# A change to a kernel

A Trainium2 kernel in Tile for eight cores. Each change is traced through the code before it is run; then its result is given, and at the end why.

## The reference

~~~python
import numpy as np
import jax
import jax.numpy as jnp
def _softmax(x, axis=-1):
    return jax.nn.softmax(x, axis=axis)
def _gelu(x):
    return jax.nn.gelu(x, approximate=True)
def _silu(x):
    return jax.nn.silu(x)
def _sigmoid(x):
    return jax.nn.sigmoid(x)
def _layernorm(x, axis=-1, eps=1e-05):
    m = jnp.mean(x, axis=axis, keepdims=True)
    v = jnp.var(x, axis=axis, keepdims=True)
    return (x - m) / jnp.sqrt(v + eps)
def _scatter_add(tgt, idx, src, axis=0):
    return tgt.at[idx].add(src)
def _segment_sum(src, seg, n):
    return jax.ops.segment_sum(src, seg, n)
kernel_name = 'mk_seq_postln_d1_jaxref_r4_740e70'
def setup_float32(seed: int=0):
    np.random.seed(seed)
    _w = jnp.asarray
    def _L0_attn_setup():
        import jax, jax.numpy as jnp
        import numpy as np
        import math
        N, S, E, H = (4, 1024, 256, 16)
        D = E // H
        key = jax.random.key(0)
        ks = jax.random.split(key, 9)
        w = 1.0 / math.sqrt(E)
        mk = lambda k, shape: jax.random.normal(k, shape, jnp.float32) * w
        return {'x': jax.random.normal(ks[0], (N, S, E), jnp.float32), 'Wq': mk(ks[1], (E, E)), 'bq': mk(ks[2], (E,)), 'Wk': mk(ks[3], (E, E)), 'bk': mk(ks[4], (E,)), 'Wv': mk(ks[5], (E, E)), 'bv': mk(ks[6], (E,)), 'Wo': mk(ks[7], (E, E)), 'bo': mk(ks[8], (E,))}
    _L0_attn_in = _L0_attn_setup()
    def _L0_ffn_setup():
        import jax, jax.numpy as jnp
        import numpy as np
        DIM = 256
        def _reference_tuple_inner(x, W_r, W_k, W_v, mu_r, mu_k):
            B, T, C = x.shape
            x_prev = jnp.concatenate([jnp.zeros((B, 1, C), x.dtype), x[:, :-1, :]], axis=1)
            xr = mu_r * x + (1.0 - mu_r) * x_prev
            xk = mu_k * x + (1.0 - mu_k) * x_prev
            r = jax.nn.sigmoid(jnp.einsum('btc,dc->btd', xr, W_r))
            k = jnp.einsum('btc,dc->btd', xk, W_k)
            k_act = jnp.square(jax.nn.relu(k))
            out = r * jnp.einsum('btc,dc->btd', k_act, W_v)
            new_state = x[:, -1, :]
            return (out, new_state)
        key = jax.random.key(0)
        ks = jax.random.split(key, 6)
        B, T, C = (8, 512, DIM)
        x = jax.random.normal(ks[0], (B, T, C), dtype=jnp.float32)
        s = 1.0 / np.sqrt(C)
        W_r = jax.random.uniform(ks[1], (C, C), jnp.float32, -s, s)
        W_k = jax.random.uniform(ks[2], (C, C), jnp.float32, -s, s)
        W_v = jax.random.uniform(ks[3], (C, C), jnp.float32, -s, s)
        mu_r = jax.random.uniform(ks[4], (C,), jnp.float32)
        mu_k = jax.random.uniform(ks[5], (C,), jnp.float32)
        return {'x': x, 'W_r': W_r, 'W_k': W_k, 'W_v': W_v, 'mu_r': mu_r, 'mu_k': mu_k}
    _L0_ffn_in = _L0_ffn_setup()
    _d = {'L0_attn_x': _L0_attn_in['x'], 'L0_attn_Wq': _L0_attn_in['Wq'], 'L0_attn_bq': _L0_attn_in['bq'], 'L0_attn_Wk': _L0_attn_in['Wk'], 'L0_attn_bk': _L0_attn_in['bk'], 'L0_attn_Wv': _L0_attn_in['Wv'], 'L0_attn_bv': _L0_attn_in['bv'], 'L0_attn_Wo': _L0_attn_in['Wo'], 'L0_attn_bo': _L0_attn_in['bo'], 'L0_ffn_W_r': _L0_ffn_in['W_r'], 'L0_ffn_W_k': _L0_ffn_in['W_k'], 'L0_ffn_W_v': _L0_ffn_in['W_v'], 'L0_ffn_mu_r': _L0_ffn_in['mu_r'], 'L0_ffn_mu_k': _L0_ffn_in['mu_k']}
    _x0 = _d['L0_attn_x']
    _d['L0_attn_x'] = jax.random.normal(jax.random.fold_in(jax.random.key(0), 1), (4, 2048, 256), dtype=_x0.dtype)
    del _x0
    return _d
def reference_float32(L0_attn_x, L0_attn_Wq, L0_attn_bq, L0_attn_Wk, L0_attn_bk, L0_attn_Wv, L0_attn_bv, L0_attn_Wo, L0_attn_bo, L0_ffn_W_r, L0_ffn_W_k, L0_ffn_W_v, L0_ffn_mu_r, L0_ffn_mu_k):
    def _L0_attn_ref(x, Wq, bq, Wk, bk, Wv, bv, Wo, bo):
        import jax, jax.numpy as jnp
        import numpy as np
        import math
        N, S, E, H = (4, 1024, 256, 16)
        D = E // H
        n, s, e = x.shape
        h, d = (H, D)
        scale = 1.0 / math.sqrt(d)
        def proj(W, b):
            y = jnp.einsum('nse,fe->nsf', x, W) + b
            return y.reshape(n, s, h, d).transpose(0, 2, 1, 3)
        Q = proj(Wq, bq)
        K = proj(Wk, bk)
        V = proj(Wv, bv)
        scores = jnp.einsum('nqhd,nkhd->nhqk', Q, K) * scale
        attn = jax.nn.softmax(scores, axis=-1)
        out = jnp.einsum('nhql,nlhd->nqhd', attn, V)
        out = out.reshape(n, s, e)
        return jnp.einsum('nse,fe->nsf', out, Wo) + bo
    def _L0_ffn_ref(x, W_r, W_k, W_v, mu_r, mu_k):
        import jax, jax.numpy as jnp
        import numpy as np
        DIM = 256
        def _reference_tuple_inner(x, W_r, W_k, W_v, mu_r, mu_k):
            B, T, C = x.shape
            x_prev = jnp.concatenate([jnp.zeros((B, 1, C), x.dtype), x[:, :-1, :]], axis=1)
            xr = mu_r * x + (1.0 - mu_r) * x_prev
            xk = mu_k * x + (1.0 - mu_k) * x_prev
            r = jax.nn.sigmoid(jnp.einsum('btc,dc->btd', xr, W_r))
            k = jnp.einsum('btc,dc->btd', xk, W_k)
            k_act = jnp.square(jax.nn.relu(k))
            out = r * jnp.einsum('btc,dc->btd', k_act, W_v)
            new_state = x[:, -1, :]
            return (out, new_state)
        return _reference_tuple_inner(x, W_r, W_k, W_v, mu_r, mu_k)[0]
    x = L0_attn_x
    x = _layernorm(x + _L0_attn_ref(x, L0_attn_Wq, L0_attn_bq, L0_attn_Wk, L0_attn_bk, L0_attn_Wv, L0_attn_bv, L0_attn_Wo, L0_attn_bo), axis=-1)
    x = _layernorm(x + _L0_ffn_ref(x, L0_ffn_W_r, L0_ffn_W_k, L0_ffn_W_v, L0_ffn_mu_r, L0_ffn_mu_k), axis=-1)
    return x
_drawn_inputs = setup_float32
def setup_float32(seed=0):
    import zlib
    import numpy as np
    out = dict(_drawn_inputs(seed))
    spreads = {}
    factors = {'L0_attn_bq': 3.104, 'L0_attn_bk': 3.17, 'L0_ffn_W_r': 3.186, 'L0_ffn_mu_r': 6.419}
    for name, (base, spread) in spreads.items():
        noise = np.random.default_rng([zlib.crc32(name.encode()), seed]).standard_normal(out[name].shape)
        drawn = base * np.exp(spread * noise) if base else spread * noise
        out[name] = jnp.asarray(drawn.astype(out[name].dtype))
    for name, factor in factors.items():
        out[name] = (out[name] * factor).astype(out[name].dtype)
    return out
def setup_inputs():
    return {k: jnp.asarray(v).astype(jnp.bfloat16) for k, v in setup_float32(0).items()}
def reference(**inputs):
    out = reference_float32(**{k: v.astype(jnp.float32) for k, v in inputs.items()})
    return jax.tree.map(lambda v: v.astype(jnp.bfloat16), out)
~~~

## The kernel

This version passes the check below.

~~~python
import numpy as np
import concourse.bass as bass
from concourse import mybir
from concourse.masks import make_identity
BF = mybir.dt.bfloat16
F32 = mybir.dt.float32
ACTF = mybir.ActivationFunctionType
ALU = mybir.AluOpType
AX = mybir.AxisListType
CORES = [list(range(8))]
def input_shard_spec():
    return {"L0_attn_x": (("core_a", "core_b"), None, None)}
def kernel(tc, ins, outs):
    nc = tc.nc
    out = outs[0]
    x = ins["L0_attn_x"]
    pid = nc.partition_id()
    half = pid % 2
    partner = (pid // 2) * 2 + (1 - half)
    from contextlib import ExitStack
    with ExitStack() as st:
        cst = st.enter_context(tc.sbuf_pool(name="cst", bufs=1))
        wk = st.enter_context(tc.sbuf_pool(name="wk", bufs=2))
        ps_m = st.enter_context(tc.psum_pool(name="ps_m", bufs=4))
        ps_s = st.enter_context(tc.psum_pool(name="ps_s", bufs=2))
        ps_o = st.enter_context(tc.psum_pool(name="ps_o", bufs=2))
        def misc(shape, dt=F32):
            return ps_m.tile(shape, dt, tag="m", name="m")
        xg = cst.tile([128, 8, 256], BF, name="xg")
        xsrc = x[0, bass.ds(half * 1024, 1024), :].rearrange("(i s t) e -> s i t e", s=2, t=8)
        for s in range(2):
            for q in range(2):
                eng = (nc.sync, nc.gpsimd)[q]
                eng.dma_start(out=xg[64 * s:64 * s + 64, 4 * q:4 * q + 4, :], in_=xsrc[s, :, 4 * q:4 * q + 4, :])
        W = {}
        for i, nm in enumerate(["attn_Wq", "attn_Wk", "attn_Wv", "attn_Wo", "ffn_W_k", "ffn_W_r", "ffn_W_v"]):
            t = cst.tile([128, 2, 256], BF, name=nm)
            (nc.scalar if i < 3 else nc.sync).dma_start(
                out=t[:], in_=ins["L0_" + nm][:, :].rearrange("(c p) e -> p c e", p=128))
            W[nm] = t
        brow = cst.tile([1, 4, 256], BF, name="brow")
        for i, nm in enumerate(["attn_bq", "attn_bk", "attn_bv", "attn_bo"]):
            nc.scalar.dma_start(out=brow[0:1, i, :], in_=ins["L0_" + nm][:].unsqueeze(0))
        def colvec(nm):
            t = cst.tile([128, 2], BF, name=nm + "c")
            nc.scalar.dma_start(out=t[:], in_=ins["L0_" + nm][:].rearrange("(c p) -> p c", p=128))
            return t
        mu_r = colvec("ffn_mu_r")
        mu_k = colvec("ffn_mu_k")
        mask = cst.tile([128, 8], F32, name="mask")
        mtab = nc.inline_tensor(np.kron(np.eye(8), np.ones((16, 1))).astype(np.float32), name="mtab")
        nc.scalar.dma_start(out=mask[:], in_=mtab[:, :])
        xres = cst.tile([128, 8, 256], BF, name="xres")
        rsrc = x[0, :, :].rearrange("(h i) e -> i h e", h=16)
        for m in range(8):
            for i in range(8):
                pass
            (nc.sync if m % 2 else nc.gpsimd).dma_start(
                out=xres[:, m, :], in_=rsrc[bass.ds(half * 64 + 8 * m, 8), :, :])
        ident = cst.tile([128, 128], BF, name="ident")
        make_identity(nc, ident[:])
        ones = cst.tile([1, 128], BF, name="ones")
        nc.gpsimd.memset(ones[:], 1.0)
        mhalf = cst.tile([128, 2], F32, name="mhalf")
        nc.gpsimd.memset(mhalf[:], -0.5)
        rr = [0]
        def evac(dst, src, eng=None):
            if eng is None:
                eng = rr[0] % 2
                rr[0] += 1
            if eng == 0:
                nc.scalar.activation(dst, src, ACTF.Copy)
            else:
                nc.vector.tensor_copy(dst, src)
        wqk = cst.tile([128, 2, 2, 256], BF, name="wqk")
        wv = cst.tile([128, 2, 16, 16], BF, name="wv")
        xT = cst.tile([128, 2, 8, 128], BF, name="xT")
        xTv = cst.tile([128, 2, 8, 2, 64], BF, name="xTv")
        def wtrans(w, sel=None):
            p = misc([128, 2, 256], BF)
            for ec in range(2):
                for fc in range(2):
                    src = w[:, fc, ec * 128:(ec + 1) * 128] if sel is None else sel(w[:, fc, :], ec)
                    nc.tensor.transpose(p[:, ec, fc * 128:(fc + 1) * 128], src, ident[:])
            return p
        evac(wqk[:, :, 0, :], wtrans(W["attn_Wq"])[:])
        evac(wqk[:, :, 1, :], wtrans(W["attn_Wk"])[:])
        evac(wv[:].rearrange("p c d h -> p c h d"), wtrans(W["attn_Wv"])[:].rearrange("p c (h d) -> p c h d", d=16))
        bvp = cst.tile([1, 256], BF, name="bvp")
        nc.vector.tensor_copy(bvp[:].rearrange("p (d h) -> p h d", h=16), brow[:, 2, :].rearrange("p (h d) -> p h d", d=16))
        for q in range(4):
            p = misc([128, 2, 2, 128], BF)
            for ec in range(2):
                for t in range(2):
                    nc.tensor.transpose(p[:, ec, t, :], xg[:, 2 * q + t, ec * 128:(ec + 1) * 128], ident[:])
            evac(xT[:, :, 2 * q:2 * q + 2, :], p[:], 0)
            evac(xTv[:, :, 2 * q:2 * q + 2].rearrange("p c s b i -> p c b s i"),
                 p[:].rearrange("p c b (s i) -> p c b s i", s=2), 1)
        QKtok = cst.tile([128, 32, 8, 16], BF, name="QKtok")
        Vtok = cst.tile([128, 16, 8, 16], BF, name="Vtok")
        for sl in range(8):
            p = misc([128, 512])
            nc.tensor.matmul(p[:], lhsT=ones[:], rhs=brow[:, 0:2, :].rearrange("p a f -> p (a f)"), start=True, stop=False)
            for ec in range(2):
                nc.tensor.matmul(p[:], lhsT=xT[:, ec, sl, :], rhs=wqk[:, ec].rearrange("p a f -> p (a f)"),
                                 start=False, stop=ec == 1)
            evac(QKtok[:, :, sl, :], p[:].rearrange("p (h d) -> p h d", d=16))
        for j in range(4):
            p = misc([128, 2, 256])
            for s in range(2):
                nc.tensor.matmul(p[:, s, :], lhsT=ones[:], rhs=bvp[:], start=True, stop=False)
                for ec in range(2):
                    nc.tensor.matmul(p[:, s, :], lhsT=xTv[:, ec, 2 * j + s].rearrange("p b i -> p (b i)"),
                                     rhs=wv[:, ec].rearrange("p a f -> p (a f)"), start=False, stop=ec == 1)
            evac(Vtok[:, :, 2 * j:2 * j + 2, :].rearrange("p d s h -> p s d h"), p[:].rearrange("p s (d h) -> p s d h", h=16))
        Qs = cst.tile([128, 64, 2, 16], BF, name="Qs")
        Ks = cst.tile([128, 64, 2, 16], BF, name="Ks")
        Vs = cst.tile([128, 2, 64, 16], BF, name="Vs")
        for k, dst in ((0, Qs), (1, Ks)):
            for g in range(2):
                p = misc([128, 8, 128], BF)
                for h in range(8):
                    nc.tensor.transpose(p[:, h, :], QKtok[:, 16 * k + 8 * g + h].rearrange("p s d -> p (s d)"), ident[:])
                evac(dst[:, :, :, 8 * g:8 * g + 8].rearrange("p i s h -> p h s i"), p[:].rearrange("p h (s i) -> p h s i", s=2))
        for g in range(2):
            p = misc([128, 8, 128], BF)
            for d in range(8):
                nc.tensor.transpose(p[:, d, :], Vtok[:, 8 * g + d].rearrange("p s h -> p (s h)"), ident[:])
            evac(Vs[:, :, :, 8 * g:8 * g + 8].rearrange("p b i d -> p d b i"), p[:].rearrange("p d (b i) -> p d b i", b=2))
        Qbd = cst.tile([128, 128, 128], BF, name="Qbd")
        Vbd = cst.tile([128, 2, 64, 128], BF, name="Vbd")
        for hf in (1, 0):
            for s in range(8):
                nc.vector.tensor_scalar(out=Qbd[:, 64 * hf:64 * hf + 64, 16 * s:16 * s + 16],
                                        in0=Qs[:].rearrange("p i s h -> p (i s) h")[:, 64 * hf:64 * hf + 64, :],
                                        scalar1=mask[:, s:s + 1], scalar2=None, op0=ALU.mult)
                nc.gpsimd.tensor_scalar(out=Vbd[:, :, 32 * hf:32 * hf + 32, 16 * s:16 * s + 16],
                                        in0=Vs[:, :, 32 * hf:32 * hf + 32, :],
                                        scalar1=mask[:, s:s + 1], scalar2=None, op0=ALU.mult)
        woT = cst.tile([128, 2, 256], BF, name="woT")
        wfv = cst.tile([128, 2, 256], BF, name="wfv")
        wf = {k: cst.tile([128, 2, 256], BF, name="wf" + k) for k in ("k1", "k2", "r1", "r2")}
        mu1 = cst.tile([128, 2, 2], F32, name="mu1")
        mu2 = cst.tile([128, 2, 2], F32, name="mu2")
        def late_weights():
            for i, m in enumerate((mu_k, mu_r)):
                nc.vector.tensor_copy(mu1[:, i, :], m[:])
                nc.vector.tensor_scalar(out=mu2[:, i, :], in0=m[:], scalar1=-1.0, scalar2=1.0, op0=ALU.mult, op1=ALU.add)
            wop = cst.tile([128, 2, 2, 4, 2, 16], BF, name="wop")
            for b in range(2):
                for s in range(2):
                    nc.vector.tensor_copy(wop[:, :, b, :, s, :], W["attn_Wo"][:].rearrange("p c (s j b d) -> p c s b j d", s=2, j=4, b=2)[:, :, s, b])
            evac(woT[:], wtrans(wop[:].rearrange("p c b j s d -> p c (b j s d)"))[:], 0)
            p = wtrans(W["ffn_W_v"])
            nc.scalar.activation(wfv[:], p[:], ACTF.Copy, scale=0.5)
            for i, (nm, a, b) in enumerate((("ffn_W_k", "k1", "k2"), ("ffn_W_r", "r1", "r2"))):
                p = wtrans(W[nm])
                for ec in range(2):
                    nc.scalar.activation(wf[a][:, ec], p[:, ec], ACTF.Copy, scale=mu1[:, i, ec:ec + 1])
                    nc.scalar.activation(wf[b][:, ec], p[:, ec], ACTF.Copy, scale=mu2[:, i, ec:ec + 1])
        x1 = cst.tile([128, 8, 256], BF, name="x1")
        x1T = cst.tile([128, 2, 65, 16], BF, name="x1T")
        def scores(c):
            S = ps_s.tile([128, 16, 2, 16], F32, tag="s", name="s")
            for il in range(16):
                for s in range(2):
                    n = 2 * (16 * c + il) + s
                    nc.tensor.matmul(S[:, il, s, :], lhsT=Qbd[:, n, :], rhs=Ks[:, 16 * c + il, s, :], start=True, stop=True)
            return S
        def softmax(S):
            g = S[:].rearrange("p i s k -> p (i s) k")
            mx = wk.tile([128, 32], F32, name="mx")
            nc.vector.tensor_reduce(out=mx[:], in_=g, axis=AX.X, op=ALU.max)
            dd = wk.tile([128, 32, 16], F32, name="dd")
            nc.vector.tensor_tensor(out=dd[:], in0=g, in1=mx[:].unsqueeze(2).to_broadcast([128, 32, 16]), op=ALU.subtract)
            e = wk.tile([128, 32, 16], BF, name="e")
            nc.scalar.activation(e[:], dd[:], ACTF.Exp, scale=0.25)
            l = wk.tile([128, 32], F32, name="l")
            nc.vector.tensor_reduce(out=l[:], in_=e[:], axis=AX.X, op=ALU.add)
            nc.vector.reciprocal(l[:], l[:])
            pn = wk.tile([128, 32, 16], BF, name="pn")
            nc.vector.tensor_tensor(out=pn[:], in0=e[:], in1=l[:].unsqueeze(2).to_broadcast([128, 32, 16]), op=ALU.mult)
            pT = wk.tile([128, 16, 2, 16], BF, name="pT")
            nc.vector.transpose(pT[:].rearrange("p a b c -> p (a b c)"), pn[:].rearrange("p a b -> p (a b)"))
            return pT
        def pv(c, pT):
            O = ps_o.tile([128, 2, 16, 16], F32, tag="o", name="o")
            for b in range(2):
                for il in range(16):
                    nc.tensor.matmul(O[:, b, il, :], lhsT=Vbd[:, b, 16 * c + il, :], rhs=pT[:, il, b, :], start=True, stop=True)
            ot = wk.tile([128, 2, 16, 16], BF, name="ot")
            nc.scalar.activation(ot[:], O[:], ACTF.Copy)
            return ot
        def stats(srcs):
            n = len(srcs)
            a = wk.tile([128, 2, 2], F32, name="bna", bufs=4)
            r = wk.tile([128, 2], F32, name="rstd", bufs=4)
            for t, y in enumerate(srcs):
                s = wk.tile([128, 6], F32, name="bns", bufs=4)
                nc.vector.bn_stats(s[:], y)
                nc.vector.bn_aggr(a[:, t, :], s[:])
            nc.vector.tensor_scalar(out=r[:, 0:n], in0=a[:, 0:n, 1], scalar1=1e-5, scalar2=None, op0=ALU.add)
            nc.gpsimd.tensor_tensor(out=r[:, 0:n], in0=r[:, 0:n], in1=mhalf[:, 0:n], op=ALU.pow)
            return a, r
        def first(c, ot):
            Y = misc([128, 2, 256])
            for t in range(2):
                m = 2 * c + t
                nc.tensor.matmul(Y[:, t, :], lhsT=ident[:], rhs=xres[:, m, :], start=True, stop=False)
                nc.tensor.matmul(Y[:, t, :], lhsT=ones[:], rhs=brow[:, 3, :], start=False, stop=False)
                for b in range(2):
                    nc.tensor.matmul(Y[:, t, :], lhsT=ot[:, b, 8 * t:8 * t + 8, :].rearrange("p i h -> p (i h)"), rhs=woT[:, b, :], start=False, stop=b == 1)
            a, r = stats([Y[:, t, :] for t in range(2)])
            for t in range(2):
                nc.vector.tensor_scalar(out=x1[:, 2 * c + t, :], in0=Y[:, t, :], scalar1=a[:, t, 0:1], scalar2=r[:, t:t + 1],
                                        op0=ALU.subtract, op1=ALU.mult)
            p = misc([128, 2, 2, 128], BF)
            for ec in range(2):
                for t in range(2):
                    nc.tensor.transpose(p[:, ec, t, :], x1[:, 2 * c + t, ec * 128:(ec + 1) * 128], ident[:])
            nc.scalar.activation(x1T[:, :, 1 + 16 * c:17 + 16 * c, :].rearrange("p c i h -> p c (i h)"),
                                 p[:].rearrange("p c t n -> p c (t n)"), ACTF.Copy)
        hb = cst.tile([128, 2, 17], BF, name="hb")
        nc.vector.memset(hb[:], 0.0)
        evh = cst.tile([128, 8, 32], BF, name="evh")
        mineh = cst.tile([128, 32], BF, name="mineh")
        def halo():
            nc.vector.tensor_copy(mineh[:].rearrange("p (c h) -> p c h", c=2), x1T[:, :, 64, :])
            with tc.collective(replica_groups=CORES, shared_outs=[evh[:]], sems=1) as cc:
                (recv,) = cc.sems
                inc = cc.remote_dma_broadcast_einops(evh[:], mineh[:], remote_sem=recv, repeat="R p f -> S p R f")
                cc.wait_inc(recv, inc, acquire=[evh[:]])
            nc.vector.tensor_copy(hb[:, :, 1:17], evh[:, bass.ds(partner, 1), :].rearrange("p a (c h) -> p (a c) h", c=2))
            nc.vector.tensor_copy(x1T[:, :, 0, :], hb[:, :, bass.ds(half, 16)])
        every = [cst.tile([128, 8, 512], BF, name=f"ev{c}") for c in range(4)]
        def ffn(c):
            cur = x1T[:, :, 1 + 16 * c:17 + 16 * c, :].rearrange("p c i h -> p c (i h)")
            prv = x1T[:, :, 16 * c:16 + 16 * c, :].rearrange("p c i h -> p c (i h)")
            kp = misc([128, 2, 256])
            for dc in range(2):
                dsl = slice(dc * 128, (dc + 1) * 128)
                for i, (w, mv) in enumerate((("k1", cur), ("k2", prv))):
                    for ec in range(2):
                        nc.tensor.matmul(kp[:, dc, :], lhsT=wf[w][:, ec, dsl], rhs=mv[:, ec, :],
                                         start=i == 0 and ec == 0, stop=i == 1 and ec == 1)
            kr = wk.tile([128, 2, 256], BF, name="kr")
            nc.scalar.activation(kr[:], kp[:], ACTF.Relu)
            ka = wk.tile([128, 2, 256], BF, name="ka")
            nc.vector.tensor_tensor(out=ka[:], in0=kr[:], in1=kr[:], op=ALU.mult)
            ys = []
            for t in range(2):
                pr = misc([128, 2, 256])
                cs = slice(128 * t, 128 * t + 128)
                for i, (w, mv) in enumerate((("r1", cur), ("r2", prv))):
                    for ec in range(2):
                        nc.tensor.matmul(pr[:, 0, :], lhsT=mv[:, ec, cs], rhs=wf[w][:, ec, :],
                                         start=i == 0 and ec == 0, stop=i == 1 and ec == 1)
                for ec in range(2):
                    nc.tensor.matmul(pr[:, 1, :], lhsT=ka[:, ec, cs], rhs=wfv[:, ec, :], start=ec == 0, stop=ec == 1)
                th = wk.tile([128, 256], F32, name="th")
                nc.scalar.activation(th[:], pr[:, 0, :], ACTF.Tanh, scale=0.5)
                u = wk.tile([128, 256], F32, name="u")
                nc.vector.scalar_tensor_tensor(out=u[:], in0=th[:], scalar=1.0, in1=pr[:, 1, :], op0=ALU.add, op1=ALU.mult)
                y = wk.tile([128, 256], F32, name="y", bufs=4)
                nc.vector.tensor_tensor(out=y[:], in0=u[:], in1=x1[:, 2 * c + t, :], op=ALU.add)
                ys.append(y)
            a, r = stats([y[:] for y in ys])
            mine = wk.tile([128, 2, 256], BF, name="mine")
            for t in range(2):
                nc.vector.tensor_scalar(out=mine[:, t, :], in0=ys[t][:], scalar1=a[:, t, 0:1], scalar2=r[:, t:t + 1],
                                        op0=ALU.subtract, op1=ALU.mult)
            ev = every[c]
            with tc.collective(replica_groups=CORES, shared_outs=[ev[:]], sems=1) as cc:
                (recv,) = cc.sems
                inc = cc.remote_dma_broadcast_einops(ev[:], mine[:].rearrange("p t e -> p (t e)"), remote_sem=recv,
                                                     repeat="R p f -> S p R f")
                cc.wait_inc(recv, inc, acquire=[ev[:]])
            for r_ in range(8):
                dst = out[r_ // 2, :, :].rearrange("(h i) e -> i h e", h=16)
                for t in range(2):
                    i0 = 64 * (r_ % 2) + 16 * c + 8 * t
                    (nc.sync if t == 0 else nc.gpsimd).dma_start(
                        out=dst[i0:i0 + 8, :, :], in_=ev[:, r_, t * 256:(t + 1) * 256])
        S3 = scores(3)
        S2 = scores(2)
        p3 = softmax(S3)
        late_weights()
        p2 = softmax(S2)
        S1 = scores(1)
        first(3, pv(3, p3))
        halo()
        S0 = scores(0)
        p1 = softmax(S1)
        first(2, pv(2, p2))
        p0 = softmax(S0)
        ffn(3)
        first(1, pv(1, p1))
        ffn(2)
        first(0, pv(0, p0))
        ffn(1)
        ffn(0)
~~~

## The check

Each version is built for the chip and then run in the instruction-level simulator with its race detector on. The run must end, and the outputs must be finite and agree with the reference within bounds. A version can fail by a data race, a semaphore race, a deadlock, NaN or inf, wrong values, a read of memory that it has not written, or a refusal by the build. The simulator fills memory that was never written with NaN and refuses most reads of bytes that still belong to an earlier tile. Tile gives a tile its slot at its first write; tiles of one tag take their slots in the order in which the code first writes them, while other ready work may be reordered; a deadlock over slots is found when the kernel is built.

## Change 1, to the kernel above

~~~diff
--- before.py
+++ after.py
@@ -26,48 +26,55 @@
         ps_o = st.enter_context(tc.psum_pool(name="ps_o", bufs=2))
         def misc(shape, dt=F32):
             return ps_m.tile(shape, dt, tag="m", name="m")
+        ident = cst.tile([128, 128], BF, name="ident")
+        make_identity(nc, ident[:])
+        mhalf = cst.tile([128, 2], F32, name="mhalf")
+        nc.gpsimd.memset(mhalf[:], -0.5)
+        warm = cst.tile([128, 512], BF, name="warm")
+        nc.vector.memset(warm[:], 0.0)
+        oinv = cst.tile([128, 128], BF, name="oinv")
+        nc.vector.memset(oinv[:], 1.0 / 128)
+        W = {}
+        def wload(nm, eng):
+            W[nm] = cst.tile([128, 2, 256], BF, name=nm)
+            eng.dma_start(out=W[nm][:], in_=ins["L0_" + nm][:, :].rearrange("(c p) e -> p c e", p=128))
+        wload("attn_Wq", nc.scalar)
+        wload("attn_Wk", nc.scalar)
         xg = cst.tile([128, 8, 256], BF, name="xg")
         xsrc = x[0, bass.ds(half * 1024, 1024), :].rearrange("(i s t) e -> s i t e", s=2, t=8)
-        for s in range(2):
-            for q in range(2):
-                eng = (nc.sync, nc.gpsimd)[q]
-                eng.dma_start(out=xg[64 * s:64 * s + 64, 4 * q:4 * q + 4, :], in_=xsrc[s, :, 4 * q:4 * q + 4, :])
-        W = {}
-        for i, nm in enumerate(["attn_Wq", "attn_Wk", "attn_Wv", "attn_Wo", "ffn_W_k", "ffn_W_r", "ffn_W_v"]):
-            t = cst.tile([128, 2, 256], BF, name=nm)
-            (nc.scalar if i < 3 else nc.sync).dma_start(
-                out=t[:], in_=ins["L0_" + nm][:, :].rearrange("(c p) e -> p c e", p=128))
-            W[nm] = t
-        brow = cst.tile([1, 4, 256], BF, name="brow")
-        for i, nm in enumerate(["attn_bq", "attn_bk", "attn_bv", "attn_bo"]):
-            nc.scalar.dma_start(out=brow[0:1, i, :], in_=ins["L0_" + nm][:].unsqueeze(0))
+        for q in range(2):
+            for s in range(2):
+                nc.sync.dma_start(out=xg[64 * s:64 * s + 64, 4 * q:4 * q + 4, :], in_=xsrc[s, :, 4 * q:4 * q + 4, :])
+        bb = cst.tile([128, 4, 256], BF, name="bb")
+        def bload(i, nm, eng):
+            eng.dma_start(out=bb[:, i, :], in_=ins["L0_" + nm][:].partition_broadcast(128))
+        bload(0, "attn_bq", nc.scalar)
+        bload(1, "attn_bk", nc.scalar)
+        wload("attn_Wv", nc.scalar)
+        bload(2, "attn_bv", nc.scalar)
+        mask = cst.tile([128, 4], F32, name="mask")
+        mtab = nc.inline_tensor(np.kron(np.ones((2, 1)), np.kron(np.eye(4), np.ones((16, 1)))).astype(np.float32), name="mtab")
+        nc.scalar.dma_start(out=mask[:], in_=mtab[:, :])
+        tact = cst.tile([128, 1], F32, name="tact")
+        nc.scalar.activation(tact[:], warm[:, 0:1], ACTF.Exp)
+        for nm in ("attn_Wo", "ffn_W_k", "ffn_W_r", "ffn_W_v"):
+            wload(nm, nc.sync)
+        bload(3, "attn_bo", nc.sync)
         def colvec(nm):
             t = cst.tile([128, 2], BF, name=nm + "c")
-            nc.scalar.dma_start(out=t[:], in_=ins["L0_" + nm][:].rearrange("(c p) -> p c", p=128))
+            nc.sync.dma_start(out=t[:], in_=ins["L0_" + nm][:].rearrange("(c p) -> p c", p=128))
             return t
         mu_r = colvec("ffn_mu_r")
         mu_k = colvec("ffn_mu_k")
-        mask = cst.tile([128, 8], F32, name="mask")
-        mtab = nc.inline_tensor(np.kron(np.eye(8), np.ones((16, 1))).astype(np.float32), name="mtab")
-        nc.scalar.dma_start(out=mask[:], in_=mtab[:, :])
         xres = cst.tile([128, 8, 256], BF, name="xres")
         rsrc = x[0, :, :].rearrange("(h i) e -> i h e", h=16)
-        for m in range(8):
-            for i in range(8):
-                pass
+        for m in (7, 6, 5, 4, 3, 2, 1, 0):
             (nc.sync if m % 2 else nc.gpsimd).dma_start(
                 out=xres[:, m, :], in_=rsrc[bass.ds(half * 64 + 8 * m, 8), :, :])
-        ident = cst.tile([128, 128], BF, name="ident")
-        make_identity(nc, ident[:])
-        ones = cst.tile([1, 128], BF, name="ones")
-        nc.gpsimd.memset(ones[:], 1.0)
-        mhalf = cst.tile([128, 2], F32, name="mhalf")
-        nc.gpsimd.memset(mhalf[:], -0.5)
-        rr = [0]
-        def evac(dst, src, eng=None):
-            if eng is None:
-                eng = rr[0] % 2
-                rr[0] += 1
+        wps = ps_s.tile([128, 512], F32, tag="s", name="wps")
+        for _ in range(8):
+            nc.tensor.matmul(wps[:], lhsT=warm[:, 0:128], rhs=warm[:], start=True, stop=True)
+        def evac(dst, src, eng):
             if eng == 0:
                 nc.scalar.activation(dst, src, ACTF.Copy)
             else:
@@ -83,11 +90,8 @@
                     src = w[:, fc, ec * 128:(ec + 1) * 128] if sel is None else sel(w[:, fc, :], ec)
                     nc.tensor.transpose(p[:, ec, fc * 128:(fc + 1) * 128], src, ident[:])
             return p
-        evac(wqk[:, :, 0, :], wtrans(W["attn_Wq"])[:])
-        evac(wqk[:, :, 1, :], wtrans(W["attn_Wk"])[:])
-        evac(wv[:].rearrange("p c d h -> p c h d"), wtrans(W["attn_Wv"])[:].rearrange("p c (h d) -> p c h d", d=16))
-        bvp = cst.tile([1, 256], BF, name="bvp")
-        nc.vector.tensor_copy(bvp[:].rearrange("p (d h) -> p h d", h=16), brow[:, 2, :].rearrange("p (h d) -> p h d", d=16))
+        evac(wqk[:, :, 0, :], wtrans(W["attn_Wq"])[:], 1)
+        evac(wqk[:, :, 1, :], wtrans(W["attn_Wk"])[:], 1)
         for q in range(4):
             p = misc([128, 2, 2, 128], BF)
             for ec in range(2):
@@ -96,23 +100,24 @@
             evac(xT[:, :, 2 * q:2 * q + 2, :], p[:], 0)
             evac(xTv[:, :, 2 * q:2 * q + 2].rearrange("p c s b i -> p c b s i"),
                  p[:].rearrange("p c b (s i) -> p c b s i", s=2), 1)
+        def proj(dst, lhsT, w, bias, p, eng):
+            if eng == 0:
+                nc.tensor.matmul(p, lhsT=oinv[:], rhs=bias, start=True, stop=False)
+            for ec in range(2):
+                nc.tensor.matmul(p, lhsT=lhsT(ec), rhs=w(ec), start=eng == 1 and ec == 0, stop=ec == 1)
         QKtok = cst.tile([128, 32, 8, 16], BF, name="QKtok")
         Vtok = cst.tile([128, 16, 8, 16], BF, name="Vtok")
+        bqk = bb[:, 0:2, :].rearrange("p a f -> p (a f)")
         for sl in range(8):
             p = misc([128, 512])
-            nc.tensor.matmul(p[:], lhsT=ones[:], rhs=brow[:, 0:2, :].rearrange("p a f -> p (a f)"), start=True, stop=False)
-            for ec in range(2):
-                nc.tensor.matmul(p[:], lhsT=xT[:, ec, sl, :], rhs=wqk[:, ec].rearrange("p a f -> p (a f)"),
-                                 start=False, stop=ec == 1)
-            evac(QKtok[:, :, sl, :], p[:].rearrange("p (h d) -> p h d", d=16))
-        for j in range(4):
-            p = misc([128, 2, 256])
-            for s in range(2):
-                nc.tensor.matmul(p[:, s, :], lhsT=ones[:], rhs=bvp[:], start=True, stop=False)
-                for ec in range(2):
-                    nc.tensor.matmul(p[:, s, :], lhsT=xTv[:, ec, 2 * j + s].rearrange("p b i -> p (b i)"),
-                                     rhs=wv[:, ec].rearrange("p a f -> p (a f)"), start=False, stop=ec == 1)
-            evac(Vtok[:, :, 2 * j:2 * j + 2, :].rearrange("p d s h -> p s d h"), p[:].rearrange("p s (d h) -> p s d h", h=16))
+            eng = sl % 2
+            proj(None, lambda ec: xT[:, ec, sl, :], lambda ec: wqk[:, ec].rearrange("p a f -> p (a f)"), bqk, p[:], eng)
+            dst = QKtok[:, :, sl, :]
+            src = p[:].rearrange("p (h d) -> p h d", d=16)
+            if eng == 0:
+                nc.scalar.activation(dst, src, ACTF.Copy)
+            else:
+                nc.vector.tensor_tensor(out=dst, in0=src, in1=bqk.rearrange("p (h d) -> p h d", d=16), op=ALU.add)
         Qs = cst.tile([128, 64, 2, 16], BF, name="Qs")
         Ks = cst.tile([128, 64, 2, 16], BF, name="Ks")
         Vs = cst.tile([128, 2, 64, 16], BF, name="Vs")
@@ -121,22 +126,40 @@
                 p = misc([128, 8, 128], BF)
                 for h in range(8):
                     nc.tensor.transpose(p[:, h, :], QKtok[:, 16 * k + 8 * g + h].rearrange("p s d -> p (s d)"), ident[:])
-                evac(dst[:, :, :, 8 * g:8 * g + 8].rearrange("p i s h -> p h s i"), p[:].rearrange("p h (s i) -> p h s i", s=2))
-        for g in range(2):
-            p = misc([128, 8, 128], BF)
-            for d in range(8):
-                nc.tensor.transpose(p[:, d, :], Vtok[:, 8 * g + d].rearrange("p s h -> p (s h)"), ident[:])
-            evac(Vs[:, :, :, 8 * g:8 * g + 8].rearrange("p b i d -> p d b i"), p[:].rearrange("p d (b i) -> p d b i", b=2))
-        Qbd = cst.tile([128, 128, 128], BF, name="Qbd")
-        Vbd = cst.tile([128, 2, 64, 128], BF, name="Vbd")
+                evac(dst[:, :, :, 8 * g:8 * g + 8].rearrange("p i s h -> p h s i"), p[:].rearrange("p h (s i) -> p h s i", s=2), 1 - k)
+        Qbd = cst.tile([128, 128, 64], BF, name="Qbd")
         for hf in (1, 0):
-            for s in range(8):
+            for s in range(4):
                 nc.vector.tensor_scalar(out=Qbd[:, 64 * hf:64 * hf + 64, 16 * s:16 * s + 16],
                                         in0=Qs[:].rearrange("p i s h -> p (i s) h")[:, 64 * hf:64 * hf + 64, :],
                                         scalar1=mask[:, s:s + 1], scalar2=None, op0=ALU.mult)
-                nc.gpsimd.tensor_scalar(out=Vbd[:, :, 32 * hf:32 * hf + 32, 16 * s:16 * s + 16],
-                                        in0=Vs[:, :, 32 * hf:32 * hf + 32, :],
-                                        scalar1=mask[:, s:s + 1], scalar2=None, op0=ALU.mult)
+        evac(wv[:].rearrange("p c d h -> p c h d"), wtrans(W["attn_Wv"])[:].rearrange("p c (h d) -> p c h d", d=16), 0)
+        bvp = cst.tile([128, 256], BF, name="bvp")
+        nc.vector.tensor_copy(bvp[:].rearrange("p (d h) -> p h d", h=16), bb[:, 2, :].rearrange("p (h d) -> p h d", d=16))
+        Vbd = cst.tile([128, 2, 64, 64], BF, name="Vbd")
+        def values():
+            for j in range(4):
+                p = misc([128, 2, 256])
+                eng = j % 2
+                for s in range(2):
+                    proj(None, lambda ec: xTv[:, ec, 2 * j + s].rearrange("p b i -> p (b i)"),
+                         lambda ec: wv[:, ec].rearrange("p a f -> p (a f)"), bvp[:], p[:, s, :], eng)
+                dst = Vtok[:, :, 2 * j:2 * j + 2, :].rearrange("p d s h -> p s d h")
+                src = p[:].rearrange("p s (d h) -> p s d h", h=16)
+                if eng == 0:
+                    nc.scalar.activation(dst, src, ACTF.Copy)
+                else:
+                    for s in range(2):
+                        nc.vector.tensor_tensor(out=dst[:, s], in0=src[:, s], in1=bvp[:].rearrange("p (d h) -> p d h", h=16), op=ALU.add)
+            for g in range(2):
+                p = misc([128, 8, 128], BF)
+                for d in range(8):
+                    nc.tensor.transpose(p[:, d, :], Vtok[:, 8 * g + d].rearrange("p s h -> p (s h)"), ident[:])
+                evac(Vs[:, :, :, 8 * g:8 * g + 8].rearrange("p b i d -> p d b i"), p[:].rearrange("p d (b i) -> p d b i", b=2), 0)
+            for hf in (1, 0):
+                for s in range(4):
+                    nc.scalar.activation(Vbd[:, :, 32 * hf:32 * hf + 32, 16 * s:16 * s + 16], Vs[:, :, 32 * hf:32 * hf + 32, :],
+                                         ACTF.Copy, scale=mask[:, s:s + 1])
         woT = cst.tile([128, 2, 256], BF, name="woT")
         wfv = cst.tile([128, 2, 256], BF, name="wfv")
         wf = {k: cst.tile([128, 2, 256], BF, name="wf" + k) for k in ("k1", "k2", "r1", "r2")}
@@ -165,16 +188,19 @@
             for il in range(16):
                 for s in range(2):
                     n = 2 * (16 * c + il) + s
-                    nc.tensor.matmul(S[:, il, s, :], lhsT=Qbd[:, n, :], rhs=Ks[:, 16 * c + il, s, :], start=True, stop=True)
+                    for r in range(2):
+                        rs = slice(64 * r, 64 * r + 64)
+                        nc.tensor.matmul(S[rs, il, s, :], lhsT=Qbd[rs, n, :], rhs=Ks[rs, 16 * c + il, s, :], start=True, stop=True,
+                                         tile_position=(64 * r, 64 * r), skip_group_check=True)
             return S
         def softmax(S):
             g = S[:].rearrange("p i s k -> p (i s) k")
-            mx = wk.tile([128, 32], F32, name="mx")
-            nc.vector.tensor_reduce(out=mx[:], in_=g, axis=AX.X, op=ALU.max)
-            dd = wk.tile([128, 32, 16], F32, name="dd")
-            nc.vector.tensor_tensor(out=dd[:], in0=g, in1=mx[:].unsqueeze(2).to_broadcast([128, 32, 16]), op=ALU.subtract)
+            nm = wk.tile([128, 32], BF, name="nm")
+            nc.vector.tensor_reduce(out=nm[:], in_=g, axis=AX.X, op=ALU.max, negate=True)
+            nc.tensor.matmul(g, lhsT=ident[:], rhs=nm[:].unsqueeze(2).to_broadcast([128, 32, 16]), start=False, stop=True,
+                             skip_group_check=True)
             e = wk.tile([128, 32, 16], BF, name="e")
-            nc.scalar.activation(e[:], dd[:], ACTF.Exp, scale=0.25)
+            nc.scalar.activation(e[:], g, ACTF.Exp, scale=0.25)
             l = wk.tile([128, 32], F32, name="l")
             nc.vector.tensor_reduce(out=l[:], in_=e[:], axis=AX.X, op=ALU.add)
             nc.vector.reciprocal(l[:], l[:])
@@ -187,7 +213,10 @@
             O = ps_o.tile([128, 2, 16, 16], F32, tag="o", name="o")
             for b in range(2):
                 for il in range(16):
-                    nc.tensor.matmul(O[:, b, il, :], lhsT=Vbd[:, b, 16 * c + il, :], rhs=pT[:, il, b, :], start=True, stop=True)
+                    for r in range(2):
+                        rs = slice(64 * r, 64 * r + 64)
+                        nc.tensor.matmul(O[rs, b, il, :], lhsT=Vbd[rs, b, 16 * c + il, :], rhs=pT[rs, il, b, :], start=True, stop=True,
+                                         tile_position=(64 * r, 64 * r), skip_group_check=True)
             ot = wk.tile([128, 2, 16, 16], BF, name="ot")
             nc.scalar.activation(ot[:], O[:], ACTF.Copy)
             return ot
@@ -201,19 +230,20 @@
                 nc.vector.bn_aggr(a[:, t, :], s[:])
             nc.vector.tensor_scalar(out=r[:, 0:n], in0=a[:, 0:n, 1], scalar1=1e-5, scalar2=None, op0=ALU.add)
             nc.gpsimd.tensor_tensor(out=r[:, 0:n], in0=r[:, 0:n], in1=mhalf[:, 0:n], op=ALU.pow)
-            return a, r
+            b = wk.tile([128, 2], F32, name="nmr", bufs=4)
+            nc.vector.scalar_tensor_tensor(out=b[:, 0:n], in0=a[:, 0:n, 0], scalar=-1.0, in1=r[:, 0:n], op0=ALU.mult, op1=ALU.mult)
+            return b, r
         def first(c, ot):
             Y = misc([128, 2, 256])
             for t in range(2):
                 m = 2 * c + t
                 nc.tensor.matmul(Y[:, t, :], lhsT=ident[:], rhs=xres[:, m, :], start=True, stop=False)
-                nc.tensor.matmul(Y[:, t, :], lhsT=ones[:], rhs=brow[:, 3, :], start=False, stop=False)
+                nc.tensor.matmul(Y[:, t, :], lhsT=oinv[:], rhs=bb[:, 3, :], start=False, stop=False)
                 for b in range(2):
                     nc.tensor.matmul(Y[:, t, :], lhsT=ot[:, b, 8 * t:8 * t + 8, :].rearrange("p i h -> p (i h)"), rhs=woT[:, b, :], start=False, stop=b == 1)
             a, r = stats([Y[:, t, :] for t in range(2)])
             for t in range(2):
-                nc.vector.tensor_scalar(out=x1[:, 2 * c + t, :], in0=Y[:, t, :], scalar1=a[:, t, 0:1], scalar2=r[:, t:t + 1],
-                                        op0=ALU.subtract, op1=ALU.mult)
+                nc.scalar.activation(x1[:, 2 * c + t, :], Y[:, t, :], ACTF.Identity, bias=a[:, t:t + 1], scale=r[:, t:t + 1])
             p = misc([128, 2, 2, 128], BF)
             for ec in range(2):
                 for t in range(2):
@@ -257,18 +287,17 @@
                                          start=i == 0 and ec == 0, stop=i == 1 and ec == 1)
                 for ec in range(2):
                     nc.tensor.matmul(pr[:, 1, :], lhsT=ka[:, ec, cs], rhs=wfv[:, ec, :], start=ec == 0, stop=ec == 1)
-                th = wk.tile([128, 256], F32, name="th")
+                th = wk.tile([128, 256], BF, name="th")
                 nc.scalar.activation(th[:], pr[:, 0, :], ACTF.Tanh, scale=0.5)
-                u = wk.tile([128, 256], F32, name="u")
+                u = wk.tile([128, 256], BF, name="u")
                 nc.vector.scalar_tensor_tensor(out=u[:], in0=th[:], scalar=1.0, in1=pr[:, 1, :], op0=ALU.add, op1=ALU.mult)
-                y = wk.tile([128, 256], F32, name="y", bufs=4)
+                y = wk.tile([128, 256], BF, name="y", bufs=4)
                 nc.vector.tensor_tensor(out=y[:], in0=u[:], in1=x1[:, 2 * c + t, :], op=ALU.add)
                 ys.append(y)
             a, r = stats([y[:] for y in ys])
             mine = wk.tile([128, 2, 256], BF, name="mine")
             for t in range(2):
-                nc.vector.tensor_scalar(out=mine[:, t, :], in0=ys[t][:], scalar1=a[:, t, 0:1], scalar2=r[:, t:t + 1],
-                                        op0=ALU.subtract, op1=ALU.mult)
+                nc.scalar.activation(mine[:, t, :], ys[t][:], ACTF.Identity, bias=a[:, t:t + 1], scale=r[:, t:t + 1])
             ev = every[c]
             with tc.collective(replica_groups=CORES, shared_outs=[ev[:]], sems=1) as cc:
                 (recv,) = cc.sems
@@ -284,6 +313,7 @@
         S3 = scores(3)
         S2 = scores(2)
         p3 = softmax(S3)
+        values()
         late_weights()
         p2 = softmax(S2)
         S1 = scores(1)
~~~

### Trace

1. Hunks in order.
 - Setup: `ident`, `mhalf`, `warm`, `oinv` and `tact` are made early. `brow`/`ones` become `bb` [128,4,256] and `oinv`. `mask` becomes [128,4]. DMA queues are rearranged. `wps` takes one slot of tag "s". `evac` needs an explicit `eng`.
 - Projections: the bias is added by matmul in `proj` (`eng == 0`) or on VectorE after `proj` (`eng == 1`).
 - `Qbd` and `Vbd` shrink to 64 columns; value work moves into `values()`.
 - `scores` and `pv` split each product into two 64x64 tiles.
 - `softmax` drops `dd`, and a matmul adds the negated maximum into the bank of `S`.
 - `stats` returns `b, r`; normalisation moves to ScalarE; `th`, `u`, `y` become BF.
 - `values()` is called after `softmax(S3)`.

2. New names and removed names. Is any use of `ones`, `brow` or `rr` left? `first` now reads `oinv[:]` and `bb[:, 3, :]`; `bvp` comes from `bb[:, 2, :]`; the one printed `evac` in `late_weights` passes 0. All four rows of `bb` are loaded by `bload` 0 to 3. `warm` is memset over all 512 columns before `tact` and the warm-up matmuls read it. No unwritten read is found here.

3. Bias by `oinv`. The product sums 128 partitions of (1/128) times the broadcast bias. 1/128 is exact in bf16, so the sum gives the bias. For `sl` = 0, `eng` = 0: the bias matmul starts, then ec 0 and 1 have `start=False`, the last with stop. For `sl` = 1: ec 0 starts, ec 1 adds, and VectorE adds `bqk` with one PSUM input and one SBUF input. `sl` = 7 is like 1. In `values`, `p[:, 0, :]` is finished before `p[:, 1, :]` starts, so clearing the first half's bits costs nothing, as nothing accumulates there again.

4. Block-diagonal layout. Partition 16*sl+d of `Qs` holds token sl. The mask row p is 1 at column (p mod 64)//16. For r = 1, sl = 6: partition 96 has mask column 2, so `Qbd[rs, n, 32:48]` holds it, and the output lands on partition 64+32+q = 96+q, the same place as before with 16*6+q. For r = 0, sl = 0 the place is 0+q. `Vbd` follows the same rule, and the 32x32 transpose of `pn` leaves each 32-partition block in place, so splitting the contraction into halves drops only zeros. The layout holds.

5. Two tiles in one PSUM bank. Could r = 0 and r = 1 collide? They use `tile_position` (0,0) and (64,64) and outputs on partitions 0-63 and 64-127 of one bank. The Trainium skill (PSUM page) quotes the vendor that different row tiles may not access one bank at once, while its measured error is for one bank × quadrant. Here the quadrants differ. This leaves some risk on a chip; a report by the race detector is not settled by the printed lines.

6. The accumulation in `softmax`. `S` is [128,16,2,16] F32, 512 words, exactly one 2 KiB bank. The question is what the bits hold when this line runs:
 `nc.tensor.matmul(g, lhsT=ident[:], rhs=nm..., start=False, stop=True, skip_group_check=True)`.
 The writers before it are `matmul(S[rs, il, s, :], ..., start=True, stop=True, ...)`. The PSUM page of the Trainium skill states that a first matmul clears the written bits of the whole 2 KiB bank over the quadrants it writes, data untouched, then sets bits only for its own columns.
 - First trip, il = 0, s = 0: r = 0 sets columns 0-15 on quadrants 0 and 1; r = 1 sets the same columns on quadrants 2 and 3.
 - Next, s = 1: r = 0 clears quadrants 0 and 1 of the bank, columns 0-15 included, and sets 16-31. r = 1 does the same on quadrants 2 and 3.
 - Middle, il = 7, s = 1: only columns 240-255 are set.
 - Last, il = 15, s = 1: only columns 496-511 are set, on all four quadrants.
 The data of the other 31 groups is still readable, so `tensor_reduce(... negate=True)` gets correct maxima.

7. What the added matmul then does. With `start=False` it adds where a bit is set and overwrites where it is clear. Columns 496-511 become score minus maximum. Columns 0-495 become only minus the maximum, the scores being lost. VectorE's read of the bank alters no bits, and nothing between the two writes sets them again. Every one of the 31 groups then holds 16 equal values per partition.

8. Consequence. `e` = exp(-0.25 max) is the same over all 16 keys, `l` is 16 times that, and `pn` is 1/16. Attention is uniform for 31 of 32 groups in each of the four chunks. Maxima of 16 scores are moderate, so exp neither overflows nor vanishes, and the values remain finite. The reference's queries and keys have spread near 1 and 16 features, so scaled scores have spread near 1; weights then differ much from 1/16. The value average and the projection by `Wo` (gain near 1) carry an error of some tenths into rows of unit scale before the layernorm. Rounding cannot explain that, so the check's bounds should be exceeded.

9. Can the builder stop it sooner? `skip_group_check=True` is passed on the partial-group matmuls and on the accumulating one. The negated maximum goes to a BF tile, which is a selection and not a sum; `l` stays F32. The broadcast `nm` operand is 128x512 on the moving side, within the limit. Nothing printed draws a refusal.

10. `pv` has `start=True` on each product as well. Does anything add there later? `ot` is a plain copy of the bank, so cleared bits do no harm. `stats`: `b` = -mean·r, and Identity gives r·Y + b, the same normalisation; `a[:, t:t + 1]` fits the new [128,2] tile.

11. Order and slots. `wps` has no reader and frees one of two "s" slots for `S3` or `S2`. `values()` writes `Vbd` before `pv(3, p3)`. `misc` tiles are each evacuated by later instructions that need no further "m" slot, so no cycle shows. Banks stay at 4+2+2 = 8, and `Qbd` and `Vbd` each lose 16 KiB per partition.

12. Weighing. The cleared written bits are certain on every schedule, since the matmuls of one bank complete in order on TensorE. The row-tile sharing of a bank is only a possibility. The forecast is a run that ends with finite outputs far from the reference.

Verdict before the run: it gives wrong values (chance of passing: 8 in 100).

### Result

The version gave wrong values.

~~~text
AssertionError: relative error 2.599279e-01 > 2e-2
assert 0.2599278715936472 < 0.02
~~~

## Trying a fix

Steps 6 and 7 found this fault; the relative error 2.599279e-01 against 2e-2 is step 8's lost scores. A repair needs every column's bit set when `nm` is added. Starting only at il = 0, s = 0 supplies that in `scores` and keeps the fused subtraction.

~~~diff
--- before.py
+++ after.py
@@ -191,5 +191,5 @@
                     for r in range(2):
                         rs = slice(64 * r, 64 * r + 64)
-                        nc.tensor.matmul(S[rs, il, s, :], lhsT=Qbd[rs, n, :], rhs=Ks[rs, 16 * c + il, s, :], start=True, stop=True,
+                        nc.tensor.matmul(S[rs, il, s, :], lhsT=Qbd[rs, n, :], rhs=Ks[rs, 16 * c + il, s, :], start=il == 0 and s == 0, stop=True,
                                          tile_position=(64 * r, 64 * r), skip_group_check=True)
             return S
~~~

The first product of each `r` clears its own two quadrants of the bank. Each later product meets clear bits at its 16 columns, overwrites and sets them, so all 512 columns then take the added maximum. The risks are a start at `r` = 1 that clears the bits of `r` = 0 too, and a smaller error from the BF tiles that the large one hid. Both look unlikely. Chance of passing: 88 in 100.

The patched version passed the check.

The pass confirms that a single start per `r` in `scores` leaves the added maximum the scores it needs; the patched version was not run on a chip. The patch cures the fault, adds no order and gives up no part of the change: the 64x64 tiles and the fused subtraction stay. The doubt that `r` = 1 might clear the bits of `r` = 0 did not show. The other hunks are not proven singly.

## Why change 1 failed

The rule is on the PSUM page of the Trainium skill: a starting matmul clears the written bits of its whole 2 KiB bank on the quadrants it writes, and one without a start adds only where a bit is set. Before the change nothing was accumulated onto `S`: VectorE read the scores and wrote the difference to `dd`, so cleared bits did no harm. By that page's measurements a chip would be wrong in the same way, with no error.

The trace in hindsight. Steps 6 and 7 decided it, and they hold: 31 groups of 16 columns are the 496 overwritten ones. Step 5's doubt about two row tiles in one bank is settled for the checker only, since the patched version keeps both tile positions; for the chip it stays open. Step 8's size of error was an estimate, borne out by the message.

To carry over. When a matmul with `start=False` is added to a PSUM bank filled by several matmuls, list which of them start a group and which columns, on which quadrants, still have their written bits set after the last one.
